# A change to a kernel

A Trainium2 kernel in raw Bass. Each change is traced through the code before it is run; then its result is given, and at the end why.

## The inputs

The reference program's inputs, by name, type and shape:

~~~text
L0_attn_x: float32 [4, 1024, 128]
L0_attn_qkv_w: float32 [384, 128]
L0_attn_qkv_b: float32 [384]
L0_attn_out_w: float32 [128, 128]
L0_attn_out_b: float32 [128]
L0_ffn_ws1: float32 [128, 128]
L0_ffn_bs1: float32 [128]
L0_ffn_ws2: float32 [128, 128]
L0_ffn_bs2: float32 [128]
L0_ffn_We1: float32 [31, 128, 128]
L0_ffn_Be1: float32 [31, 128]
L0_ffn_We2: float32 [31, 128, 128]
L0_ffn_Be2: float32 [31, 128]
L0_ffn_Wr: float32 [128, 31]
L0_ffn_br: float32 [31]
~~~

## The kernel

This version passes the check below. Parts that the changes do not touch are left out, as marked.

~~~python
from contextlib import ExitStack
import concourse.bass as bass
from concourse import mybir
F32 = mybir.dt.float32
BF16 = mybir.dt.bfloat16
I32 = mybir.dt.int32
U32 = mybir.dt.uint32
ALU = mybir.AluOpType
ACT = mybir.ActivationFunctionType
AXX = mybir.AxisListType.X
P = 128
LN_EPS = 1e-5
FEATURE_EPS = 1e-6
DEN_EPS = 1e-6
RSQRT_SEED = 0x5F3759DF
def macaron_kernel(nc, x_in, qkv_w, qkv_b, out_w, out_b, ws1, bs1, ws2, bs2,
                   we1, be1, we2, be2, wr, br, out):
    BATCH, SEQ, D = x_in.shape
    E, _, F = we1.shape
    TOPK = 3
    HEADS, HD = 16, D // 16
    HA = HD + 1
    TILES = BATCH * SEQ // P
    GROUPS = 2
    GT = TILES // GROUPS
    BT = SEQ // P
    QUADS = GT // 4
    PAIRS = GT * P * TOPK
    SLOT_TILES = PAIRS // P - 1 + E
    CH = 3
    CHUNKS = SLOT_TILES // CH
    RING = 4
# ... lines 33 to 43 left out
    with ExitStack() as ctx:
        def sb(name, shape, dt=F32):
            return ctx.enter_context(nc.sbuf_tensor(name, shape, dt))
        def sem(name):
            return ctx.enter_context(nc.semaphore(name))
        bank = [ctx.enter_context(nc.psum_tensor(f"bank{i}", [P, 512], F32)) for i in range(8)]
        experts = sb("experts", [P, E, W_COLS])
        be1_rows = sb("be1_rows", [E, F])
        be2_aug = sb("be2_aug", [P, 4, D])
        wr_sb = sb("wr_sb", [P, E])
        br_all = sb("br_all", [P, E])
# ... lines 55 to 97 stand in the diff
        half_gate = sb("half_gate", [P, TILES, TOPK])
        count_i = sb("count_i", [P, E], I32)
        count_t = sb("count_t", [P, E], I32)
# ... lines 101 to 105 left out
        slot_f = sb("slot_f", [P, GT, TOPK])
        slots = sb("slots", [P, TILES, TOPK], U32)
        ended = sb("ended", [P, E])
# ... lines 109 to 114 stand in the diff
        hT = sb("hT", [P, 2, CH * P])
        ys_out = sb("ys_out", [P, RING, CH, D])
        zeros = ys_out[:, 0, 0, :]
        xaT = sharedT[:, 0:2 * 4 * P].rearrange("p (b n) -> p b n", b=2)
        xa = sharedT[:, 2 * 4 * P:3 * 4 * P].rearrange("p (t d) -> p t d", d=D)
        qk_relu = sb("qk_relu", [P, 2 * D])
        qk = sb("qk", [P, 2, 2 * D])
        v_aug = sb("v_aug", [P, 2, HEADS, HA])
        kv = w_ring[:].rearrange("p r u w -> p (r u w)")[:, 0:2 * HEADS * HA * HD].rearrange(
            "p (b h e d) -> p b h e d", b=2, e=HA, d=HD)
        weighed = hot_slots[:].rearrange("p t k e -> p (t k e)")[:, 0:HEADS * HA * HD].rearrange(
            "p (h e d) -> p h e d", e=HA, d=HD)
        num_den = sb("num_den", [P, HEADS, HA])
        den = sb("den", [P, HEADS])
        den_inv = sb("den_inv", [P, HEADS])
        attn_o = sb("attn_o", [P, D])
        q_oT = sb("q_oT", [P, 2, P])
        state = sb("state", [P, HEADS * HA])
        x_loaded = [sem(f"x_loaded{g}") for g in range(GROUPS)]
# ... lines 134 to 139 stand in the diff
        pool_step = sem("pool_step")
# ... lines 141 to 146 stand in the diff
        exp_asked = sem("exp_asked")
# ... lines 148 to 153 stand in the diff
        expert_row_done = sem("expert_row_done")
        shared_h_done = sem("shared_h_done")
        sharedT_ready = sem("sharedT_ready")
        gates_transposed = sem("gates_transposed")
        gatesT_ready = sem("gatesT_ready")
        shared_out_done = sem("shared_out_done")
        shared_out_read = sem("shared_out_read")
        router_done = sem("router_done")
        xs_scattered = [sem(f"xs_scattered{g}") for g in range(GROUPS)]
        xs_loaded = [sem(f"xs_loaded{r}") for r in range(RING)]
# ... lines 164 to 168 left out
        y_done = sem("y_done")
        ys_ready = sem("ys_ready")
        ys_stored = [sem(f"ys_stored{r}") for r in range(RING)]
# ... lines 172 to 183 stand in the diff
        state_ready = sem("state_ready")
        attn_o_ready = sem("attn_o_ready")
        q_o_transposed = sem("q_o_transposed")
# ... lines 187 to 190 left out
        x_attended = sem("x_attended")
# ... lines 192 to 194 left out
        N_ATTN_W = 4
# ... lines 196 to 198 left out
        def chunk_steps(eng, q, step):
            first = q * CHUNKS
            for c in range(2):
                step(first + c, 0, c == 0, False)
            loops = (CHUNKS - 2) // RING - 1
            with eng.Fori(0, loops) as i:
                for c in range(RING):
                    step(first + 2 + c, i, False, False)
            for c in range(2 + RING * loops, CHUNKS):
                step(first + c, 0, False, c == CHUNKS - 1)
        def of_chunk(chunks, c, i):
            if isinstance(i, int):
                return chunks[:, c + RING * i, :, :]
            return chunks[:, bass.ds(i * RING + c, 1), :, :].rearrange("p c u d -> p (c u) d")
        def wait_chunks(eng, semaphore, n, i, each=1):
            if isinstance(i, int):
                if n + RING * i > 0:
# ... lines 216 to 221 stand in the diff
            def load(dst, src, done):
                sp.dma_start(dst, src).then_inc(done, 16)
            def zero_slots(g):
                sp.dma_start(xs_rows[g].rearrange("(t p) d -> p t d", p=P),
                             zeros.unsqueeze(1).broadcast_to([P, SLOT_TILES, D])).then_inc(slots_zeroed[g], 16)
            load(x[:, 0:GT, :], x_tok[:, 0:GT, :], x_loaded[0])
            load(wr_sb[:], wr, router_w_loaded)
            load(br_all[:], br.unsqueeze(0).broadcast_to([P, E]), router_w_loaded)
            load(ws1_sb[:], ws1, router_w_loaded)
            load(ws2_sb[:], ws2, router_w_loaded)
            load(bs1_col[:], bs1.unsqueeze(1), router_w_loaded)
# ... lines 233 to 240 stand in the diff
                load(be2_aug[RP * j + E:RP * j + RP, j, :], bs2.unsqueeze(0), router_w_loaded)
            load(x[:, GT:2 * GT, :], x_tok[:, GT:2 * GT, :], x_loaded[1])
            zero_slots(0)
# ... lines 244 to 249 stand in the diff
                def load_chunk(C, i):
                    wait_chunks(sp, xs_transposed, C - RING + 1, i)
                    sp.dma_start(xs_in[:, C % RING, :, :], of_chunk(xs_chunks[g], C - q * CHUNKS, i)
                                 ).then_inc(xs_loaded[C % RING], 16)
                def step(C, i, head, tail):
# ... lines 255 to 257 left out
                    if C + 2 < (q + 1) * CHUNKS:
                        load_chunk(C + 2, i)
                chunk_steps(sp, q, step)
            for q in range(2 * GROUPS):
                load_slots(q)
            for j in range(TILES // 4):
                sp.wait_ge(x_final, j + 1)
                sp.dma_start(out_tok[:, 4 * j:4 * j + 4, :], x[:, 4 * j:4 * j + 4, :]).then_inc(out_stored, 16)
            sp.wait_ge(out_stored, 16 * (TILES // 4))
        @block.gpsimd
        def _(pool):
# ... lines 269 to 271 left out
            def link(ins):
                made[0] += 1
                ins.then_inc(pool_step, 1)
                pool.wait_ge(pool_step, made[0])
            pool.memset(ident[:], 0.0)
# ... lines 277 to 283 stand in the diff
            pool.memset(gates[:], 1.0)
            pool.iota(expert_ids[:], [[1, E]], base=0, channel_multiplier=0, allow_small_or_imprecise_dtypes=True)
            link(pool.iota(row_id[:], [[1, 1]], base=0, channel_multiplier=1, allow_small_or_imprecise_dtypes=True))
# ... lines 287 to 292 left out
            link(pool.affine_select(out=head_mask[:], in_=head_mask[:], compare_op=ALU.is_ge, fill=0.0, base=0,
                                    pattern=[[-HD, HEADS], [0, HA]], channel_multiplier=1))
            pool.affine_select(out=head_mask[:], in_=head_mask[:], compare_op=ALU.is_ge, fill=0.0, base=HD - 1,
                               pattern=[[HD, HEADS], [0, HA]], channel_multiplier=-1).then_inc(consts_made, 1)
            def scatter(q):
                g = q % GROUPS
                pool.wait_ge(slots_zeroed[g], 16)
                pool.wait_ge(slots_ready, q + 1)
                for t in range(g * GT, (g + 1) * GT):
                    for k in range(TOPK):
                        pool.indirect_dma_start(xs_rows[g], bass.IndirectOffsetOnAxis(slots[:, t, k:k + 1], 0),
                                                xn[:, t, :], None).then_inc(xs_scattered[g], 16)
            def gather(q):
                g = q % GROUPS
                for r, n in enumerate(stored_before((q + 1) * CHUNKS)):
                    pool.wait_ge(ys_stored[r], 16 * n)
                for j in range(QUADS):
                    n = q * QUADS + j
                    if n >= 2:
                        pool.wait_ge(y_gathered[n % 2], 16 * 4 * TOPK * (n // 2))
                    for t in range(g * GT + 4 * j, g * GT + 4 * j + 4):
                        for k in range(TOPK):
# ... lines 315 to 325 stand in the diff
                return act.activation(dst, src, ACT.Copy)
# ... lines 327 to 332 stand in the diff
                act.wait_ge(exp_asked, q + 1)
                act.activation(probs[:, :, 0:E], logits[:, :, 0:E], ACT.Exp).then_inc(exp_done, 1)
                for j in range(QUADS):
                    act.wait_ge(shared_h_done, q * QUADS + j + 1)
                    act.activation(sharedT[:, 512 * j:512 * j + 512], bank[2 + j % 2][:], ACT.Gelu,
                                   bias=bs1_col[:]).then_inc(sharedT_ready, 1)
                act.wait_ge(gates_transposed, q + 1)
                copy(gatesT[:].rearrange("p j t -> p (j t)"), bank[0][:]).then_inc(gatesT_ready, 1)
            def run_experts(q):
                g = q % GROUPS
                def store(C, i):
                    wait_chunks(act, ys_ready, C + 1, i)
                    act.dma_start(of_chunk(ys_chunks[g], C - q * CHUNKS, i), ys_out[:, C % RING, :, :]
                                  ).then_inc(ys_stored[C % RING], 16)
                def results(C, i):
                    wait_chunks(act, y_done, C + 1, i)
                    if C >= RING:
                        act.wait_ge(ys_stored[C % RING], 16 * (C // RING) + (i * 16 if not isinstance(i, int) else 0))
                    elif not isinstance(i, int):
                        act.wait_ge(ys_stored[C % RING], i * 16)
# ... lines 353 to 370 left out
            def attend(g):
                first = g * GT
                def normed(j):
                    n = g * QUADS + j
                    act.wait_ge(norm_ready, n + 1)
                    if n >= 1:
                        act.wait_ge(xa_transposed, n)
                    for i in range(4):
                        ins = act.activation(xa[:, i, :], x[:, first + 4 * j + i, :], ACT.Identity,
                                             bias=shift4[:, i:i + 1], scale=rstd4[:, i:i + 1])
                    ins.then_inc(xa_ready, 1)
# ... lines 382 to 385 left out
                def features(t):
                    n = first + t
                    act.wait_ge(qkv_done, n + 1)
# ... lines 389 to 391 left out
                    act.activation(qk_relu[:], bank[1][:, 0:2 * D], ACT.Relu).then_inc(relu_done, 1)
                    copy(v_aug[:, n % 2, :, 0:HD],
                         bank[1][:, 2 * D:3 * D].rearrange("p (h e) -> p h e", h=HEADS))
                    act.wait_ge(relu_done, n + 1)
                    act.activation(qk[:, n % 2, :], qk_relu[:], ACT.Copy, bias=FEATURE_EPS
                                   ).then_inc(features_ready, 1)
# ... lines 398 to 400 left out
                    lo, hi = (0, 1) if t == 0 else (1, 2) if t == GT else (0, 2)
                    copy(q_oT[:, lo:hi, :], bank[7][:, lo * P:hi * P].rearrange("p (c t) -> p c t", t=P)
                         ).then_inc(q_oT_ready, 1)
                def attended(t):
                    act.wait_ge(projected, first + t + 1)
                    copy(x[:, first + t, :], bank[7][:, 2 * P:3 * P]).then_inc(x_attended, 1)
                normed(0)
                turned(0)
                features(0)
                transposed(0)
                features(1)
# ... lines 412 to 420 left out
            for layer in range(2):
                if layer == 0:
# ... lines 423 to 426 left out
                if layer == 0:
                    for g in range(GROUPS):
                        attend(g)
                        route(GROUPS + g)
        @block.tensor
        def _(pe):
            pe.wait_ge(consts_made, 1)
            pe.wait_ge(attn_w_loaded, 16 * N_ATTN_W)
            pe.wait_ge(router_w_loaded, 16 * N_ROUTER_W)
            pe.transpose(bank[3][:, 0:E], be1_rows[:], ident[0:E, 0:E])
            for c in range(4):
                ins = pe.transpose(bank[2][:, c * P:(c + 1) * P], attn_rows[:, c, :], ident[:])
            ins.then_inc(w_transposed, 1)
# ... lines 440 to 446 stand in the diff
                        ins = pe.transpose(bank[j % 2][:, i * P:(i + 1) * P], xn[:, g * GT + 4 * j + i, :], ident[:])
                    ins.then_inc(xn_transposed, 1)
                for t in range(GT):
                    if t % 4 == 0:
                        pe.wait_ge(xnT_ready, q * QUADS + t // 4 + 1)
# ... lines 452 to 456 left out
                for j in range(QUADS):
                    if q * QUADS + j >= 2:
                        pe.wait_ge(sharedT_ready, q * QUADS + j - 1)
# ... lines 460 to 472 stand in the diff
                    ins = pe.transpose(bank[0][:, j * P:(j + 1) * P],
                                       gates[:, 4 * j:4 * j + 4, :].rearrange("p t e -> p (t e)"), ident[:])
# ... lines 475 to 479 left out
                for j in range(QUADS):
                    pe.wait_ge(sharedT_ready, q * QUADS + j + 1)
                    if q * QUADS + j >= 2:
                        pe.wait_ge(shared_out_read, q * QUADS + j - 1)
# ... lines 484 to 489 left out
                    ins.then_inc(shared_out_done, 1)
            def run_experts(q):
                pe.wait_ge(router_done, 2 * (q // 2 + 1))
                def transposes(C, i):
                    r = C % RING
                    pe.wait_ge(xs_loaded[r], 16 * (C // RING + 1) + (i * 16 if not isinstance(i, int) else 0))
# ... lines 496 to 523 left out
            def attend(g):
                first = g * GT
                burst0 = g * (GT + 1)
                def quad(j):
                    n = g * QUADS + j
                    pe.wait_ge(xa_ready, n + 1)
# ... lines 530 to 534 left out
                def project(t):
                    n = first + t
                    if t % 4 == 0:
                        pe.wait_ge(xaT_ready, n // 4 + 1)
                    if n >= 1:
                        pe.wait_ge(features_ready, n)
# ... lines 541 to 550 stand in the diff
                        ins = pe.matmul(bank[2 + c][:, 0:(b - a) * HA * HD], tri[:],
                                        kv[:, n % 2, a:b, :, :].rearrange("p h e d -> p (h e d)"),
                                        start=True, stop=True)
                    ins.then_inc(sums_done, 1)
                    if n >= 1:
                        pe.wait_ge(state_ready, n - n // BT)
                    pe.matmul(bank[5][:, 0:HEADS * HA], qk[:, n % 2, D:2 * D],
                              v_aug[:, n % 2, :, :].rearrange("p h e -> p (h e)"), start=t % BT == 0,
                              stop=True, skip_group_check=True).then_inc(state_done, 1)
                def burst(t):
                    n = burst0 + t
                    if t > 0:
                        pe.wait_ge(attn_o_ready, first + t)
                    if n >= 1:
                        pe.wait_ge(x_attended, first + max(t - 1, 0))
                        pe.wait_ge(q_oT_ready, n)
                    if t < GT:
                        pe.wait_ge(features_ready, first + t + 1)
                        ins = pe.transpose(bank[7][:, 0:P], qk[:, (first + t) % 2, 0:D], ident[:])
# ... lines 570 to 573 left out
                    if t % BT and t < GT:
                        done = (first + t) - (first + t) // BT
# ... lines 576 to 578 left out
                        pe.matmul(bank[6][:, 0:HEADS * HA], q_oT[:, 0, :], state[:], start=True, stop=True
                                  ).then_inc(carried_done, 1)
# ... lines 581 to 588 stand in the diff
                project(1)
                running_sums(0)
                project(2)
                for t in range(GT):
                    if t % 4 == 1 and t + 3 < GT:
                        quad(t // 4 + 1)
# ... lines 595 to 599 left out
            for layer in range(2):
# ... lines 601 to 603 left out
                run_experts(2 * layer)
                run_experts(2 * layer + 1)
                if layer == 0:
                    for g in range(GROUPS):
                        attend(g)
                        route(GROUPS + g)
        @block.vector
        def _(dve):
            steps = [0]
            def link(ins):
                steps[0] += 1
# ... lines 615 to 626 stand in the diff
                    ins = dve.tensor_tensor(r, s[:, :, 1], s[:, :, 4], ALU.add)
# ... lines 628 to 643 stand in the diff
                        ins = dve.tensor_tensor(a, y, y, ALU.mult)
                    elif (k - 7) % 3 == 1:
                        ins = dve.scalar_tensor_tensor(out=b, in0=a, scalar=-0.5, in1=v, op0=ALU.mult, op1=ALU.mult)
# ... lines 647 to 682 stand in the diff
                link(dve.tensor_tensor(lg, bank[6][:].rearrange("p (t e) -> p t e", e=RP)[:, :, 0:E],
                                       over_tiles(br_all[:]), ALU.add))
                link(dve.tensor_reduce(row_max[:], lg, AXX, ALU.max))
                dve.tensor_tensor(lg, lg, row_max[:].unsqueeze(2).broadcast_to([P, GT, E]), ALU.subtract
                                  ).then_inc(exp_asked, 1)
                dve.wait_ge(exp_done, q + 1)
                link(dve.tensor_reduce(row_sum[:], pr, AXX, ALU.add))
                link(dve.reciprocal(row_sum[:], row_sum[:]))
                link(dve.tensor_tensor(pr, pr, row_sum[:].unsqueeze(2).broadcast_to([P, GT, E]), ALU.mult))
                for t in range(GT):
                    ins = dve.max(top[:, t, :], probs[:, t, 0:E])
                link(ins)
                for t in range(GT):
                    ins = dve.max_index(top_id[:, t, :], top[:, t, :], probs[:, t, 0:E])
                link(dve.tensor_scalar(half_gate[:, first:first + GT, :], top[:, :, 0:TOPK], 0.5, None, ALU.mult))
                link(dve.tensor_copy(top_idf[:], top_id[:, :, 0:TOPK]))
                link(dve.tensor_tensor(one_hot[:], top_idf[:].unsqueeze(3).broadcast_to([P, GT, TOPK, E]),
                                       expert_ids[:].unsqueeze(1).unsqueeze(1).broadcast_to([P, GT, TOPK, E]),
                                       ALU.is_equal))
                link(dve.tensor_tensor(chosen_a[:], one_hot[:, :, 0, :], one_hot[:, :, 1, :], ALU.add))
# ... lines 703 to 709 stand in the diff
                link(dve.tensor_tensor_scan(run_end[:], run_tiles[:], zero_row[:], 0.0, ALU.add, ALU.add))
                dve.tensor_scalar(ended[:], run_end[:], row_id[:, 0:1], None, ALU.is_le)
                link(dve.tensor_tensor(run_base[:], run_end[:], run_tiles[:], ALU.subtract))
                link(dve.tensor_reduce(tile_expert[:], ended[:], AXX, ALU.add))
# ... lines 714 to 719 stand in the diff
                                       slot_of[:].unsqueeze(2).broadcast_to([P, GT, TOPK, E]), ALU.mult))
                link(dve.tensor_reduce(slot_f[:], hot_slots[:], AXX, ALU.add))
                dve.tensor_copy(slots[:, first:first + GT, :], slot_f[:]).then_inc(slots_ready, 1)
                dve.wait_ge(expert_row_done, q + 1)
                link(dve.tensor_copy(expert_tab[0:1, g * P:g * P + P], bank[6][0:1, P:2 * P]))
                for j in range(QUADS):
                    dve.wait_ge(shared_out_done, q * QUADS + j + 1)
                    xq = x[:, first + 4 * j:first + 4 * j + 4, :].rearrange("p t d -> p (t d)")
# ... lines 728 to 734 stand in the diff
                def expert_ids_of(c, n, i):
                    at = g * P + c * CH
                    at = slice(at, at + n * CH) if isinstance(i, int) else bass.ds(i * (RING * CH) + at, n * CH)
                    _, ids = nc.values_load_multi_w_load_instructions(
                        expert_tab[0:1, at], engines=(mybir.EngineType.DVE,), min_val=0, max_val=E - 1,
                        skip_runtime_bounds_check_because="the table's values are capped at E - 1")
                    return {c + k: ids[k * CH:(k + 1) * CH] for k in range(n)}
                def weights(C, i):
                    wait_chunks(dve, y_done, C - RING + 1, i)
                    for u, e in enumerate(ids[C - q * CHUNKS]):
                        ins = dve.tensor_copy(w_ring[:, C % RING, u:u + 1, :], experts[:, bass.ds(e, 1), :])
# ... lines 746 to 751 left out
                def step(C, i, head, tail):
                    c = C - q * CHUNKS
                    if c < 2 or (c - 2) % RING == 0:
                        a, b = (0, 2) if c == 0 else (2, 3) if c == 1 else (c + 1, min(c + 1 + RING, CHUNKS))
                        ids.update(expert_ids_of(a, b - a, i))
                    if head:
                        weights(C, i)
                        turned(C, i)
# ... lines 760 to 765 stand in the diff
            def add_choice(q, j, k):
                n = q * QUADS + j
                if k == 0:
                    dve.wait_ge(y_gathered[n % 2], 16 * 4 * TOPK * (n // 2 + 1))
                first = (q % GROUPS) * GT + 4 * j
                for t in range(first, first + 4):
                    ins = dve.scalar_tensor_tensor(out=x[:, t, :], in0=y_tok[:, t, k, :],
                                                   scalar=half_gate[:, t, k:k + 1], in1=x[:, t, :],
# ... lines 774 to 818 stand in the diff
                    qh = qk[:, n % 2, 0:D].rearrange("p (h d) -> p h d", h=HEADS)
                    for c, (a, b) in enumerate(HEAD_CUTS):
                        s = bank[2 + c][:, 0:(b - a) * HA * HD].rearrange("p (h e d) -> p h e d", e=HA, d=HD)
                        ins = dve.tensor_tensor(weighed[:, a:b, :, :], s,
                                                qh[:, a:b, :].unsqueeze(2).broadcast_to([P, b - a, HA, HD]), ALU.mult)
# ... lines 824 to 826 left out
                    summed = mark(dve.tensor_reduce(num_den[:], weighed[:], AXX, ALU.add))
                    gap(t, 2)
                    dve.wait_ge(dve_step, summed)
# ... lines 830 to 838 left out
                    guarded = mark(dve.tensor_scalar(den[:], num_den[:, :, HD], DEN_EPS, None, ALU.max))
                    gap(t, 4)
                    dve.wait_ge(dve_step, guarded)
                    inverted = mark(dve.reciprocal(den_inv[:], den[:]))
                    if t % BT != BT - 1:
                        dve.wait_ge(state_done, n + 1)
                        dve.tensor_tensor(state[:], bank[5][:, 0:HEADS * HA],
                                          head_mask[:].rearrange("p h e -> p (h e)"), ALU.mult
                                          ).then_inc(state_ready, 1)
                    dve.wait_ge(dve_step, inverted)
                    if n >= 1:
                        dve.wait_ge(q_o_transposed, g * (GT + 1) + t + min(t, 1))
# ... lines 851 to 862 stand in the diff
                if layer == 0:
                    route(0)
                    route(1)
                run_experts(2 * layer)
                run_experts(2 * layer + 1)
                for g in range(GROUPS):
                    if layer == 0:
                        attend(g)
                        route(GROUPS + g)
                    else:
                        for j in range(QUADS):
                            for k in range(TOPK - 1):
                                link(add_choice(GROUPS + g, j, k))
                            add_choice(GROUPS + g, j, TOPK - 1).then_inc(x_final, 1)
# ... lines 877 to 895 left out
~~~

## The check

Each version is built for the chip and then run in the instruction-level simulator with its race detector on. The run must end, and the outputs must be finite and agree with the reference within bounds. A version can fail by a data race, a semaphore race, a deadlock, NaN or inf, wrong values, a read of memory that it has not written, or a refusal by the build. The simulator fills memory that was never written with NaN and refuses most reads of bytes that still belong to an earlier tile.

## Change 1, to the kernel above

~~~diff
--- before.py
+++ after.py
@@ -55,43 +55,39 @@
         ws1_sb = sb("ws1_sb", [P, F])
         ws2_sb = sb("ws2_sb", [P, D])
         bs1_col = sb("bs1_col", [P, 1])
-        attn_rows = sb("attn_rows", [P, 4, D])
         attn_wT = sb("attn_wT", [P, 4, D])
-        qkv_bias = sb("qkv_bias", [1, 3 * D])
-        out_bias = sb("out_bias", [1, D])
+        bias_parts = sb("bias_parts", [1, 3, 4 * D], BF16)
+        bias3 = sb("bias3", [3, 4 * D], BF16)
         ident = sb("ident", [P, P])
         tri = sb("tri", [P, P])
-        ones_row = sb("ones_row", [1, P])
         before = sb("before", [P, P], BF16)
         ones = sb("ones", [P, P], BF16)
         head_mask = sb("head_mask", [P, HEADS, HA])
-        expert_ids = sb("expert_ids", [P, E])
+        expert_ids = sb("expert_ids", [P, E], BF16)
         row_id = sb("row_id", [P, 1])
         x = sb("x", [P, TILES, D])
         xn = sb("xn", [P, TILES, D])
         xnT = sb("xnT", [P, GT * P])
         sharedT = sb("sharedT", [P, GT * P])
-        stats = sb("stats", [P, GT, 6])
-        mean = sb("mean", [P, GT])
-        var = sb("var", [P, GT])
-        rstd = sb("rstd", [P, GT])
-        tmp_a = sb("tmp_a", [P, GT])
-        tmp_b = sb("tmp_b", [P, GT])
+        def norm_buffers(name, n):
+            return [sb(f"{name}_stats", [P, n, 6])] + [
+                sb(f"{name}_{what}", [P, n], I32 if what == "bits" else F32)
+                for what in ("mean", "var", "rstd", "a", "b", "bits", "bits_value", "shift")]
+        group_norm = norm_buffers("group", GT)
+        quad_norm = norm_buffers("quad", 4)
+        scratch_col = sb("scratch_col", [P, 1])
         rstd4 = sb("rstd4", [P, 4])
         shift4 = sb("shift4", [P, 4])
-        shift = sb("shift", [P, GT])
-        seed = sb("seed", [P, GT], I32)
-        seed_f = sb("seed_f", [P, GT])
         logits = sb("logits", [P, GT, RP])
         probs = sb("probs", [P, GT, RP])
         row_max = sb("row_max", [P, GT])
         row_sum = sb("row_sum", [P, GT])
         top = sb("top", [P, GT, 8])
         top_id = sb("top_id", [P, GT, 8], U32)
-        top_idf = sb("top_idf", [P, GT, TOPK])
-        one_hot = sb("one_hot", [P, GT, TOPK, E])
+        top_idf = sb("top_idf", [P, GT, TOPK], BF16)
+        one_hot = sb("one_hot", [P, GT, TOPK, E], BF16)
         hot_slots = sb("hot_slots", [P, GT, TOPK, E])
-        chosen_a = sb("chosen_a", [P, GT, E])
+        chosen_a = sb("chosen_a", [P, GT, E], BF16)
         chosen = sb("chosen", [P, GT, E], BF16)
         gates = sb("gates", [P, GT, RP])
         gatesT = sb("gatesT", [P, QUADS, P])
@@ -109,6 +105,10 @@
         tile_expert = sb("tile_expert", [P, 1])
         expert_tab = sb("expert_tab", [1, GROUPS * P], I32)
         y_tok = sb("y_tok", [P, TILES, TOPK, D])
+        y_flat = y_tok[:].rearrange("p t k d -> p (t k d)")
+        attn_rows = y_flat[:, 0:4 * D].rearrange("p (c d) -> p c d", d=D)
+        bias_row = y_flat[0:1, 4 * D:8 * D]
+        bias_part = y_flat[0:1, 8 * D:12 * D]
         xs_in = sb("xs_in", [P, RING, CH, D])
         xsT = sb("xsT", [P, 2, CH * P])
         w_ring = sb("w_ring", [P, RING, CH, W_COLS])
@@ -134,6 +134,8 @@
         router_w_loaded = sem("router_w_loaded")
         attn_w_loaded = sem("attn_w_loaded")
         experts_loaded = sem("experts_loaded")
+        bias_split = sem("bias_split")
+        bias_loaded = sem("bias_loaded")
         zeros_made = sem("zeros_made")
         slots_zeroed = [sem(f"slots_zeroed{g}") for g in range(GROUPS)]
         consts_made = sem("consts_made")
@@ -141,6 +143,7 @@
         dve_step = sem("dve_step")
         w_transposed = sem("w_transposed")
         xn_ready = sem("xn_ready")
+        xn_ready_act = sem("xn_ready_act")
         xn_transposed = sem("xn_transposed")
         xnT_ready = sem("xnT_ready")
         logits_done = sem("logits_done")
@@ -148,6 +151,7 @@
         exp_done = sem("exp_done")
         chosen_ready = sem("chosen_ready")
         gates_ready = sem("gates_ready")
+        counts_done = sem("counts_done")
         ranks_done = sem("ranks_done")
         slots_ready = sem("slots_ready")
         tile_expert_ready = sem("tile_expert_ready")
@@ -172,12 +176,14 @@
         y_gathered = [sem(f"y_gathered{r}") for r in range(2)]
         norm_ready = sem("norm_ready")
         xa_ready = sem("xa_ready")
+        group_norm_ready = sem("group_norm_ready")
         xa_transposed = sem("xa_transposed")
         xaT_ready = sem("xaT_ready")
         qkv_done = sem("qkv_done")
         relu_done = sem("relu_done")
         features_ready = sem("features_ready")
         kv_ready = sem("kv_ready")
+        kv_ready_pool = sem("kv_ready_pool")
         sums_done = sem("sums_done")
         sums_read = sem("sums_read")
         state_done = sem("state_done")
@@ -216,6 +222,21 @@
                     eng.wait_ge(semaphore, each * (n + RING * i))
             else:
                 eng.wait_ge(semaphore, i * (RING * each) + each * n)
+        DVE_OUTERS = 6
+        def outer(eng, n):
+            eng.wait_ge(features_ready, n + 1)
+            if n >= 2:
+                eng.wait_ge(sums_done, n - 1)
+            k = qk[:, n % 2, D:2 * D].rearrange("p (h d) -> p h d", h=HEADS)
+            eng.tensor_tensor(kv[:, n % 2, :, :, :], k.unsqueeze(2).broadcast_to([P, HEADS, HA, HD]),
+                              v_aug[:, n % 2, :, :].unsqueeze(3).broadcast_to([P, HEADS, HA, HD]), ALU.mult
+                              ).then_inc(kv_ready if n % GT < DVE_OUTERS else kv_ready_pool, 1)
+        def wait_outer(eng, n):
+            g, t = n // GT, n % GT
+            if t < DVE_OUTERS:
+                eng.wait_ge(kv_ready, g * DVE_OUTERS + t + 1)
+            else:
+                eng.wait_ge(kv_ready_pool, g * (GT - DVE_OUTERS) + t - DVE_OUTERS + 1)
         block = ctx.enter_context(nc.Block())
         @block.sync
         def _(sp):
@@ -233,8 +254,8 @@
             load(be1_rows[:], be1, router_w_loaded)
             load(attn_rows[:, 0:3, :], qkv_w.rearrange("(c p) d -> p c d", p=P), attn_w_loaded)
             load(attn_rows[:, 3, :], out_w, attn_w_loaded)
-            load(qkv_bias[:], qkv_b.unsqueeze(0), attn_w_loaded)
-            load(out_bias[:], out_b.unsqueeze(0), attn_w_loaded)
+            load(bias_row[:, 0:3 * D], qkv_b.unsqueeze(0), attn_w_loaded)
+            load(bias_row[:, 3 * D:4 * D], out_b.unsqueeze(0), attn_w_loaded)
             sp.wait_ge(zeros_made, 2)
             for j in range(4):
                 load(be2_aug[RP * j:RP * j + E, j, :], be2, router_w_loaded)
@@ -244,6 +265,8 @@
             load(experts[:, :, 0:F], we1.rearrange("e d f -> d e f"), experts_loaded)
             load(experts[:, :, F:2 * F], we2.rearrange("e f d -> f e d"), experts_loaded)
             zero_slots(1)
+            sp.wait_ge(bias_split, 1)
+            load(bias3[:], bias_parts[:], bias_loaded)
             def load_slots(q):
                 g = q % GROUPS
                 sp.wait_ge(xs_scattered[g], 16 * GT * TOPK * (q // GROUPS + 1))
@@ -277,7 +300,6 @@
             pool.memset(tri[:], 1.0)
             pool.memset(before[:], 1.0)
             pool.memset(ones[:], 1.0)
-            pool.memset(ones_row[:], 1.0)
             pool.memset(head_mask[:], 1.0)
             pool.memset(zero_row[:], 0.0)
             pool.memset(v_aug[:], 1.0)
@@ -315,11 +337,16 @@
                             pool.indirect_dma_start(y_tok[:, t, k, :], None, ys_rows[g],
                                                     bass.IndirectOffsetOnAxis(slots[:, t, k:k + 1], 0)
                                                     ).then_inc(y_gathered[n % 2], 16)
-            for layer in range(2):
-                for g in range(GROUPS):
-                    scatter(layer * GROUPS + g)
-                for g in range(GROUPS):
-                    gather(layer * GROUPS + g)
+            scatter(0)
+            scatter(1)
+            gather(0)
+            gather(1)
+            for g in range(GROUPS):
+                for t in range(DVE_OUTERS, GT):
+                    outer(pool, g * GT + t)
+                scatter(GROUPS + g)
+            gather(2)
+            gather(3)
         @block.scalar
         def _(act):
             def copy(dst, src):
@@ -327,6 +354,15 @@
             act.wait_ge(w_transposed, 1)
             copy(attn_wT[:], bank[2][:].rearrange("p (c d) -> p c d", c=4)).then_inc(consts_made, 1)
             def route(q):
+                g = q % GROUPS
+                act.wait_ge(group_norm_ready, q + 1)
+                if q >= GROUPS:
+                    act.wait_ge(xs_scattered[g], 16 * GT * TOPK * (q // GROUPS))
+                for j in range(1, QUADS, 2):
+                    for t in range(4 * j, 4 * j + 4):
+                        ins = act.activation(xn[:, g * GT + t, :], x[:, g * GT + t, :], ACT.Identity,
+                                             bias=group_norm[8][:, t:t + 1], scale=group_norm[3][:, t:t + 1])
+                    ins.then_inc(xn_ready_act, 1)
                 for j in range(QUADS):
                     act.wait_ge(xn_transposed, q * QUADS + j + 1)
                     copy(xnT[:, 512 * j:512 * j + 512], bank[j % 2][:]).then_inc(xnT_ready, 1)
@@ -440,7 +476,7 @@
             def route(q):
                 g = q % GROUPS
                 for j in range(QUADS):
-                    pe.wait_ge(xn_ready, q * QUADS + j + 1)
+                    pe.wait_ge(xn_ready_act if j % 2 else xn_ready, q * QUADS // 2 + j // 2 + 1)
                     if q * QUADS + j >= 2:
                         pe.wait_ge(xnT_ready, q * QUADS + j - 1)
                     for i in range(4):
@@ -460,13 +496,14 @@
                     pe.matmul(bank[2 + j % 2][:], ws1_sb[:], xnT[:, 512 * j:512 * j + 512],
                               start=True, stop=True).then_inc(shared_h_done, 1)
                 pe.wait_ge(chosen_ready, q + 1)
+                for t in range(GT):
+                    ins = pe.matmul(bank[6][:, 0:E], ones[:], chosen[:, t, :], start=t == 0, stop=t == GT - 1)
+                ins.then_inc(counts_done, 1)
                 pe.matmul(bank[7][:, 0:GT * E], before[:], chosen[:].rearrange("p t e -> p (t e)"),
                           start=True, stop=False, skip_group_check=True)
                 for s in range(1, GT):
-                    pe.matmul(bank[7][:, s * E:GT * E], ones[:], chosen[:, 0:GT - s, :].rearrange("p t e -> p (t e)"),
+                    ins = pe.matmul(bank[7][:, s * E:GT * E], ones[:], chosen[:, 0:GT - s, :].rearrange("p t e -> p (t e)"),
                               start=False, stop=s == GT - 1, skip_group_check=True)
-                for t in range(GT):
-                    ins = pe.matmul(bank[6][:, 0:E], ones[:], chosen[:, t, :], start=t == 0, stop=t == GT - 1)
                 ins.then_inc(ranks_done, 1)
                 pe.wait_ge(gates_ready, q + 1)
                 for j in range(QUADS):
@@ -541,10 +578,10 @@
                     o = bank[1][:, 0:3 * D]
                     pe.matmul(o, xaT[:, (n // 4) % 2, (t % 4) * P:(t % 4 + 1) * P],
                               attn_wT[:, 0:3, :].rearrange("p c d -> p (c d)"), start=True, stop=False)
-                    pe.matmul(o, ones_row[:], qkv_bias[:], start=False, stop=True).then_inc(qkv_done, 1)
+                    pe.matmul(o, ones[0:3, :], bias3[:, 0:3 * D], start=False, stop=True).then_inc(qkv_done, 1)
                 def running_sums(t):
                     n = first + t
-                    pe.wait_ge(kv_ready, n + 1)
+                    wait_outer(pe, n)
                     if n >= 1:
                         pe.wait_ge(sums_read, n)
                     for c, (a, b) in enumerate(HEAD_CUTS):
@@ -581,8 +618,9 @@
                     if t > 0:
                         o = bank[7][:, 2 * P:3 * P]
                         pe.matmul(o, q_oT[:, 1, :], attn_wT[:, 3, :], start=True, stop=False)
-                        pe.matmul(o, ones_row[:], out_bias[:], start=False, stop=False)
+                        pe.matmul(o, ones[0:3, :], bias3[:, 3 * D:4 * D], start=False, stop=False)
                         pe.matmul(o, ident[:], x[:, first + t - 1, :], start=False, stop=True).then_inc(projected, 1)
+                pe.wait_ge(bias_loaded, 16)
                 quad(0)
                 project(0)
                 burst(0)
@@ -615,12 +653,12 @@
                 ins.then_inc(dve_step, 1)
                 dve.wait_ge(dve_step, steps[0])
             NORM_STAGES = 17
-            def norm_stage(k, first, n, at=0):
-                m, v, r, a, b = (s[:, 0:n] for s in (mean, var, rstd, tmp_a, tmp_b))
-                s, y0 = stats[:, 0:n, :], seed[:, 0:n].bitcast(F32)
+            def norm_stage(k, first, n, bufs):
+                m, v, r, a, b, bits, f, sh = (buf[:] for buf in bufs[1:])
+                s, y0 = bufs[0][:], bits.bitcast(F32)
                 if k == 0:
                     for t in range(n):
-                        ins = dve.bn_stats(stats[:, t, :], x[:, first + t, :])
+                        ins = dve.bn_stats(s[:, t, :], x[:, first + t, :])
                 elif k == 1:
                     dve.tensor_tensor(a, s[:, :, 1], s[:, :, 4], ALU.subtract)
                     dve.tensor_tensor(b, s[:, :, 2], s[:, :, 5], ALU.add)
@@ -628,16 +666,16 @@
                 elif k == 2:
                     dve.tensor_scalar(m, r, 0.5, None, ALU.mult)
                     dve.tensor_scalar(v, b, 1.0 / D, LN_EPS, ALU.mult, ALU.add)
-                    ins = dve.scalar_tensor_tensor(out=seed_f[:, 0:n], in0=a, scalar=0.25, in1=a,
+                    ins = dve.scalar_tensor_tensor(out=f, in0=a, scalar=0.25, in1=a,
                                                    op0=ALU.mult, op1=ALU.mult)
                 elif k == 3:
-                    ins = dve.tensor_tensor(v, v, seed_f[:, 0:n], ALU.add)
+                    ins = dve.tensor_tensor(v, v, f, ALU.add)
                 elif k == 4:
-                    ins = dve.tensor_scalar(seed[:, 0:n], v.bitcast(I32), 1, None, ALU.logical_shift_right)
+                    ins = dve.tensor_scalar(bits, v.bitcast(I32), 1, None, ALU.logical_shift_right)
                 elif k == 5:
-                    ins = dve.tensor_copy(seed_f[:, 0:n], seed[:, 0:n])
+                    ins = dve.tensor_copy(f, bits)
                 elif k == 6:
-                    ins = dve.tensor_scalar(seed[:, 0:n], seed_f[:, 0:n], -1.0, float(RSQRT_SEED), ALU.mult, ALU.add)
+                    ins = dve.tensor_scalar(bits, f, -1.0, float(RSQRT_SEED), ALU.mult, ALU.add)
                 elif k < 16:
                     y = y0 if k < 10 else r
                     if (k - 7) % 3 == 0:
@@ -647,36 +685,62 @@
                     else:
                         ins = dve.scalar_tensor_tensor(out=r, in0=b, scalar=1.5, in1=y, op0=ALU.add, op1=ALU.mult)
                 else:
-                    ins = dve.scalar_tensor_tensor(out=shift[:, at:at + n], in0=m, scalar=-1.0, in1=r,
+                    ins = dve.scalar_tensor_tensor(out=sh, in0=m, scalar=-1.0, in1=r,
                                                    op0=ALU.mult, op1=ALU.mult)
                 return ins
-            def norm_stats(first, n):
-                for k in range(NORM_STAGES - 1):
-                    link(norm_stage(k, first, n))
+            def norm_stats(q):
+                for k in range(NORM_STAGES):
+                    ins = norm_stage(k, (q % GROUPS) * GT, GT, group_norm)
+                    if k == NORM_STAGES - 1:
+                        ins.then_inc(group_norm_ready, 1)
+                        dve.wait_ge(group_norm_ready, q + 1)
+                    else:
+                        link(ins)
             def over_tiles(a):
                 return a.unsqueeze(1).broadcast_to([P, GT, E])
+            def group_stats(q):
+                g = q % GROUPS
+                if q < GROUPS:
+                    dve.wait_ge(x_loaded[g], 16)
+                else:
+                    dve.wait_ge(x_attended, (g + 1) * GT)
+                if q > 0:
+                    dve.wait_ge(xn_ready_act, QUADS // 2 * q)
+                norm_stats(q)
             def route(q):
                 g = q % GROUPS
                 first = g * GT
-                if q < GROUPS:
-                    dve.wait_ge(x_loaded[g], 16)
-                else:
-                    dve.wait_ge(x_attended, first + GT)
-                norm_stats(first, GT)
+                if q != 1:
+                    group_stats(q)
                 if q >= GROUPS:
                     dve.wait_ge(xs_scattered[g], 16 * GT * TOPK * (q // GROUPS))
-                for t in range(GT):
-                    ins = dve.tensor_scalar(xn[:, first + t, :], x[:, first + t, :], mean[:, t:t + 1],
-                                            rstd[:, t:t + 1], ALU.subtract, ALU.mult)
-                    if t % 4 == 3:
-                        ins.then_inc(xn_ready, 1)
-                dve.wait_ge(xn_ready, QUADS * (q + 1))
+                for j in range(0, QUADS, 2):
+                    for t in range(4 * j, 4 * j + 4):
+                        ins = dve.tensor_scalar(xn[:, first + t, :], x[:, first + t, :], group_norm[1][:, t:t + 1],
+                                                group_norm[3][:, t:t + 1], ALU.subtract, ALU.mult)
+                    ins.then_inc(xn_ready, 1)
+                dve.wait_ge(xn_ready, QUADS // 2 * (q + 1))
+                dve.wait_ge(xn_ready_act, QUADS // 2 * (q + 1))
                 xg = x[:, first:first + GT, :]
                 link(dve.scalar_tensor_tensor(out=xg, in0=xn[:, first:first + GT, :], scalar=0.5, in1=xg,
                                               op0=ALU.mult, op1=ALU.add))
                 if q == 0:
+                    group_stats(1)
+                if q == GROUPS:
+                    for k in range(QUAD_STAGES):
+                        quad_stage(1, 0, k)
+                if q == 0:
                     dve.wait_ge(w_transposed, 1)
+                    dve.wait_ge(attn_w_loaded, 16 * N_ATTN_W)
                     dve.tensor_copy(experts[:, :, 2 * F], bank[3][:, 0:E]).then_inc(consts_made, 1)
+                    for k in range(3):
+                        ins = dve.tensor_copy(bias_parts[:, k, :], bias_row[:])
+                        if k == 2:
+                            break
+                        link(ins)
+                        link(dve.tensor_copy(bias_part[:], bias_parts[:, k, :]))
+                        link(dve.tensor_tensor(bias_row[:], bias_row[:], bias_part[:], ALU.subtract))
+                    ins.then_inc(bias_split, 1)
                     dve.wait_ge(router_w_loaded, 16 * N_ROUTER_W)
                 lg, pr = logits[:, :, 0:E], probs[:, :, 0:E]
                 dve.wait_ge(logits_done, q + 1)
@@ -703,7 +767,7 @@
                 dve.tensor_tensor(chosen[:], chosen_a[:], one_hot[:, :, 2, :], ALU.add).then_inc(chosen_ready, 1)
                 dve.wait_ge(chosen_ready, q + 1)
                 dve.tensor_tensor(gates[:, :, 0:E], pr, chosen[:], ALU.mult).then_inc(gates_ready, 1)
-                dve.wait_ge(ranks_done, q + 1)
+                dve.wait_ge(counts_done, q + 1)
                 link(dve.tensor_scalar(count_i[:], bank[6][:, 0:E], float(P - 1), None, ALU.add))
                 link(dve.tensor_scalar(count_t[:], count_i[:], 7, None, ALU.logical_shift_right))
                 link(dve.tensor_copy(run_tiles[:], count_t[:]))
@@ -714,6 +778,7 @@
                 dve.tensor_scalar(tile_expert[:], tile_expert[:], float(E - 1), None, ALU.min
                                   ).then_inc(tile_expert_ready, 1)
                 link(dve.tensor_scalar(run_base[:], run_base[:], float(P), None, ALU.mult))
+                dve.wait_ge(ranks_done, q + 1)
                 link(dve.tensor_tensor(slot_of[:], bank[7][:, 0:GT * E].rearrange("p (t e) -> p t e", e=E),
                                        over_tiles(run_base[:]), ALU.add))
                 link(dve.tensor_tensor(hot_slots[:], one_hot[:],
@@ -728,7 +793,7 @@
                     dve.scalar_tensor_tensor(out=xq, in0=bank[4 + j % 2][:], scalar=0.5, in1=xq,
                                              op0=ALU.mult, op1=ALU.add).then_inc(shared_out_read, 1)
                 dve.wait_ge(shared_out_read, QUADS * (q + 1))
-                dve.tensor_copy(tmp_b[:], row_max[:]).then_inc(router_done, 1)
+                dve.tensor_copy(scratch_col[:], row_max[:, 0:1]).then_inc(router_done, 1)
                 dve.wait_ge(router_done, q + 1)
             def run_experts(q):
                 g = q % GROUPS
@@ -760,6 +825,9 @@
                     if not tail:
                         weights(C + 1, i)
                         turned(C + 1, i)
+                    if q == 1 and c >= CHUNKS - RING:
+                        for k in range((c - CHUNKS + RING) * 5, (c - CHUNKS + RING) * 5 + 5):
+                            quad_stage(0, 0, k)
                 if q == 0:
                     dve.wait_ge(experts_loaded, 32)
                 chunk_steps(dve, q, step)
@@ -774,45 +842,36 @@
                                                    op0=ALU.mult, op1=ALU.add)
                 return ins
             QUAD_STAGES = TOPK + NORM_STAGES
+            quad_step = [0]
+            def mark(ins):
+                steps[0] += 1
+                ins.then_inc(dve_step, 1)
+                return steps[0]
+            def quad_stage(g, j, k):
+                n = g * QUADS + j
+                if k > 0:
+                    dve.wait_ge(dve_step, quad_step[0])
+                if k < TOPK:
+                    ins = add_choice(g, j, k)
+                else:
+                    ins = norm_stage(k - TOPK, g * GT + 4 * j, 4, quad_norm)
+                quad_step[0] = mark(ins)
+                if k == QUAD_STAGES - 1:
+                    dve.wait_ge(dve_step, quad_step[0])
+                    if n >= 1:
+                        dve.wait_ge(xa_ready, n)
+                    dve.tensor_copy(rstd4[:], quad_norm[3][:])
+                    dve.tensor_copy(shift4[:], quad_norm[8][:]).then_inc(norm_ready, 1)
             def attend(g):
                 first = g * GT
-                quad_step = [0]
-                def mark(ins):
-                    steps[0] += 1
-                    ins.then_inc(dve_step, 1)
-                    return steps[0]
-                def quad_stage(j, k):
-                    n = g * QUADS + j
-                    if k > 0:
-                        dve.wait_ge(dve_step, quad_step[0])
-                    if k < TOPK:
-                        ins = add_choice(g, j, k)
-                    else:
-                        ins = norm_stage(k - TOPK, first + 4 * j, 4)
-                    quad_step[0] = mark(ins)
-                    if k == QUAD_STAGES - 1:
-                        dve.wait_ge(dve_step, quad_step[0])
-                        if n >= 1:
-                            dve.wait_ge(xa_ready, n)
-                        dve.tensor_copy(rstd4[:], rstd[:, 0:4])
-                        dve.tensor_copy(shift4[:], shift[:, 0:4]).then_inc(norm_ready, 1)
                 def gap(t, k):
                     if t == 0:
                         for i in range(4 * k, 4 * k + 4):
-                            quad_stage(1, i)
+                            quad_stage(g, 1, i)
                     elif t <= GT - 8 + 4:
                         j = (t + 3) // 4 + 1
                         if j < QUADS:
-                            quad_stage(j, 5 * ((t + 3) % 4) + k)
-                def outer(t):
-                    n = first + t
-                    dve.wait_ge(features_ready, n + 1)
-                    if n >= 2:
-                        dve.wait_ge(sums_done, n - 1)
-                    k = qk[:, n % 2, D:2 * D].rearrange("p (h d) -> p h d", h=HEADS)
-                    dve.tensor_tensor(kv[:, n % 2, :, :, :], k.unsqueeze(2).broadcast_to([P, HEADS, HA, HD]),
-                                      v_aug[:, n % 2, :, :].unsqueeze(3).broadcast_to([P, HEADS, HA, HD]), ALU.mult
-                                      ).then_inc(kv_ready, 1)
+                            quad_stage(g, j, 5 * ((t + 3) % 4) + k)
                 def apply(t):
                     n = first + t
                     dve.wait_ge(sums_done, n + 1)
@@ -851,12 +910,10 @@
                     dve.tensor_tensor(attn_o[:].rearrange("p (h e) -> p h e", h=HEADS), num_den[:, :, 0:HD],
                                       den_inv[:].unsqueeze(2).broadcast_to([P, HEADS, HD]), ALU.mult
                                       ).then_inc(attn_o_ready, 1)
-                for k in range(QUAD_STAGES):
-                    quad_stage(0, k)
-                outer(0)
+                outer(dve, first)
                 for t in range(GT):
-                    if t + 1 < GT:
-                        outer(t + 1)
+                    if t + 1 < DVE_OUTERS:
+                        outer(dve, first + t + 1)
                     gap(t, 0)
                     apply(t)
             for layer in range(2):
~~~

### Trace

1. The diff, hunk by hunk.
 - Buffers: `attn_rows`, `bias_row`, `bias_part` become views of `y_tok`. `bias_parts` and `bias3` are bf16. `group_norm` and `quad_norm` replace the shared norm scratch. `expert_ids`, `top_idf`, `one_hot`, `chosen_a` become bf16.
 - New semaphores: `bias_split`, `bias_loaded`, `xn_ready_act`, `counts_done`, `group_norm_ready`, `kv_ready_pool`.
 - `outer`/`wait_outer`: the first 6 outers of a group go to DVE, the rest to Pool.
 - SP: bias loads into `bias_row`, later a load of `bias3`.
 - Pool: `ones_row` memset removed, order of scatters, gathers and outers written out.
 - ACT: writes odd quads of `xn`.
 - PE: split `xn` waits, counts (bank 6) before ranks (bank 7), bias matmuls with K=3, wait on `bias_loaded`.
 - DVE: new norm buffers, `group_stats(1)` inside route(0), `quad_stage(1, 0, k)` inside route(2), bias split, `counts_done` wait, `quad_stage(0, 0, k)` in the tail of run_experts(1), outers reduced.

2. Sizes. `qkv_w` as "(c p) d" into three columns gives D=128. One `bs2` row fills `RP*j+E : RP*j+RP`, so E=RP-1; four blocks on 128 partitions give RP=32, E=31. `bank[7][:, 0:GT*E]` in 512 columns caps GT at 16. `xa` ends at column 1536 of `sharedT`, which has GT*128 columns, so GT is at least 12. With `hot_slots` holding 1152 elements and QUADS even, GT=16, QUADS=4, CHUNKS=26. SBUF growth is about 1 KiB of bias buffers against 2 KiB of `attn_rows` and small rows removed, so no space question.

3. Bias path. Do the `y_tok` views meet the gathers? They cover elements 0:1536, tiles 0 to 3. PE reads `attn_rows` before `w_transposed`; DVE waits `w_transposed` and 64 on `attn_w_loaded`. The gather into tile 0 follows `slots_ready`, raised later by DVE. Each split step is linked, and `bias_parts` reaches SP by `bias_split`. `bias3` is waited for at 16 by PE. `ones[0:3, :]` with `bias3` is bf16 by bf16. SP waits `bias_split` only after issuing both `x` loads and all weights, so no cycle forms. Closed.

4. `xn` split. PE for q=1, j=3 waits `xn_ready_act` at 2+1+1=4, which is ACT's second increment of that route. DVE reads all of `xn` after both counts reach 4. ACT reads `group_norm` after `group_norm_ready`; the next `group_stats` waits `xn_ready_act` at 2q. For q=2 ACT waits for the earlier scatters (768) before overwriting `xn`. Closed.

5. Outers. Group 1, t=5: DVE raises `kv_ready` to 12, and PE waits 6+5+1=12. Group 1, t=15: Pool count 20, PE waits 10+15-6+1=20. Slot reuse is guarded by `sums_done >= n-1`. Pool touches SBUF only. ACT's wait before reusing `qk` is in lines left out. Pool's order (outers of group 0, scatter(2), outers of group 1) matches DVE's attend(0), route(2), attend(1).

6. Counts before ranks. DVE reads bank 6 after `counts_done` while PE writes bank 7, a different bank; bank 7 is read after `ranks_done`. Closed.

7. `quad_stage(0, 0, k)` in run_experts(1). c=22..25 give k=0..4, 5..9, 10..14, 15..19, all 20 stages, outside the Fori. Its `norm_ready` becomes 1 after route(1) is over on DVE, with every `shared_out_done` of q=0,1 waited. ACT may then overwrite `sharedT`. Closed.

8. `quad_stage(1, 0, k)` in route(2). For k=19, n=4: DVE waits `xa_ready >= 4`, then raises `norm_ready` to 5. This stands just after the `xg` update, before `logits_done`, `exp_asked`, `gates_ready` and `shared_out_done` of q=2. The old code raised it at the head of attend(1), after all of route(2). What relied on that position?

9. PSUM first. PE's shared_out at j=3 waits `shared_out_read >= 4*2+3-1 = 10`, so DVE's reads of banks 6 and 7 are past. Banks 4 and 5 are rewritten in attend(1) only in `running_sums`, behind `wait_outer(pe, 16)`, `kv_ready >= 7`, raised by DVE after route(2). PSUM stays ordered in the printed lines.

10. SBUF next. `xa = sharedT[:, 2 * 4 * P:3 * 4 * P]` is columns 1024:1536. In route(2) ACT fills these bytes as quad j=2 with Gelu (`sharedT[:, 512 * j:512 * j + 512]`), for PE's shared output stage: `pe.wait_ge(sharedT_ready, q * QUADS + j + 1)`, `if q * QUADS + j >= 2: pe.wait_ge(shared_out_read, q * QUADS + j - 1)`, then matmuls (their lines are left out, but `sharedT_ready` is their operand's semaphore).

11. ACT after `gatesT_ready` of q=2 goes straight to attend(1), `normed(0)`, with n=4: `act.wait_ge(norm_ready, 5)` is already met by step 8; `act.wait_ge(xa_transposed, 4)` was met in attend(0). It then writes `xa[:, 0..3, :]`. Does anything order PE's j=2 read before it? ACT's last news from PE is `gates_transposed >= 3`, raised before the shared output loop. `shared_out_done` is waited for only by DVE, after the `norm_ready` increment. No edge remains.

12. Timing also points that way. PE at j=2 waits `shared_out_read >= 9`, which DVE gives only after `slots_ready` and `expert_row_done`, while ACT is free as soon as the gates are copied. The Trainium skill's overview says engines run in parallel and unsynchronised access to the same memory is a hazard. The write of `xa` would thus usually land before the j=2 read, corrupting values as well.

13. Weighing. Remaining places close on printed lines. Step 11 is an unordered write and read of `sharedT[:, 1024:1536]` between ACT and PE, on every schedule lacking an edge; the race detector meets it before any output comparison. The forecast is a data race in the transition from route(2) to attend(1).

Verdict before the run: it fails with a data race (chance of passing: 7 in 100).

### Result

The version failed with a data race.

~~~text
RaceCondition: Single-core race (core 0)
WRITE(sharedT) without proper synchronization with prior op WRITE(sharedT) which is Activation instruction #414, but this WRITE is only synchronized with Activation instructions through #413.
Prior Instruction I-2190 : ACT Activation wait:S[shared_h_done]>=11 out=[dt.float32@sharedT_set+1024:[[2048, 128], [1, 512]]] in=[dt.float32@bank2_set:[[512, 128], [1, 512]], dt.float32@bs1_col_set:[[1, 128], [1, 1]], 1, 0] func=ActivationFunctionType.Gelu  update:S[sharedT_ready]++1
Current Instruction I-2197 : ACT Activation wait:S[xa_transposed]>=4 out=[dt.float32@sharedT_set+1024:[[2048, 128], [1, 128]]] in=[dt.float32@x_set+2048:[[4096, 128], [1, 128]], dt.float32@shift4_set:[[4, 128], [1, 1]], dt.float32@rstd4_set:[[4, 128], [1, 1]], 0] func=ActivationFunctionType.Identity 
~~~

## Trying a fix

Steps 10 and 11 found it: `sharedT+1024` is both the quad j=2 Gelu (`shared_h_done` >= 11) and `xa` tile 0 (`xa_transposed` >= 4). The message names the two ACT writes; PE's read between is equally open. ACT needs `shared_out_done` for all route(2), covering `xaT` too.

~~~diff
--- before.py
+++ after.py
@@ -410,4 +410,6 @@
                     n = g * QUADS + j
                     act.wait_ge(norm_ready, n + 1)
+                    if j == 0:
+                        act.wait_ge(shared_out_done, (GROUPS + g) * QUADS)
                     if n >= 1:
                         act.wait_ge(xa_transposed, n)
~~~

The wait is for 8 at g=0 and 12 at g=1, the exact totals after route(1) and route(2). PE reaches 12 after reading every Gelu result, so both accesses precede `xa`. DVE gives the needed `shared_out_read` without attend(1), so no cycle forms, and the early quad stages remain. Bank 7 is read before the last shared outputs, and bank 5 stays behind `kv_ready`. Left-out bank and slot waits that relied on the late `norm_ready` are the remaining risk. Chance of passing: 87 in 100.

The patched version passed the check.

The run confirms that the wait cures the fault for the check; the patched version was not run on a chip. At g=0 the wait adds nothing, since `norm_ready` reaches 1 after route(1). ACT gives up starting `xa` during route(2)'s shared output. Raising `norm_ready` after DVE's `shared_out_done` loop would also do. That PE's read is open, and that `xaT` is covered, rests on left-out lines: likely.

## Why change 1 failed

The rule that the message applies is the check's: even two ScalarE writes to the same bytes need a wait or an explicit drain between them. ACT's latest order from PE is `gates_transposed`; before raising it, PE had waited for `sharedT_ready` only up to 8+3-1 = 10, the Gelu of j=1. Before the change, the stages for n=4 stood in attend(1), behind DVE's `shared_out_done` waits, so `norm_ready` carried the order.

On a chip. This kernel was not run on a chip.

The trace in hindsight. Steps 8, 10 and 11 decided it: early `norm_ready`, shared bytes, no edge. The pair named there was PE's read against ACT's write; the message names ACT's Gelu write against ACT's `xa` write, which the same missing wait leaves unordered. The PE pair was not reported; its matmuls are left out, so it is likely, and the repair covers it.

Step 2 is false in "about 1 KiB of bias buffers": `bias_parts` takes 3072 bytes and `bias3` 1024, together 4096. `attn_rows` (2048 bytes), `qkv_bias` (1536), `out_bias` (512) and `ones_row` (512) are removed, 4608 in all, so these buffers did not grow. The message's 2048-column `sharedT` confirms GT=16.

Step 12's corrupted values were not shown by the run, which stopped at the race. Step 13 is false in "Remaining places close on printed lines": step 5 had left the reuse of `qk` to unprinted lines. The pass of the patched version raises no objection there.

To carry over, for the check. When work that raises a semaphore is moved earlier, list every buffer whose reuse that semaphore guarded, aliased views included, and check both earlier readers and earlier writes on the waiting engine itself. Count how far the remaining waits carry the order.
